# A change to a kernel

A Trainium2 kernel in raw Bass. Each change is traced through the code before it is run; then its result is given, and at the end why.

## The inputs

From the reference program:

~~~python
kernel_name = 'mk_xattn_ffn_d1_seqx_r4_72ed70'
~~~

The reference program's inputs, by name, type and shape:

~~~text
x: float32 [2, 1024, 256]
ctx_1024: float32 [2, 154, 256]
L0_xattn_Wq: float32 [256, 256]
L0_xattn_bq: float32 [256]
L0_xattn_Wkv: float32 [256, 512]
L0_xattn_bkv: float32 [512]
L0_xattn_Wo: float32 [256, 256]
L0_xattn_bo: float32 [256]
L0_ffn_Wg: float32 [256, 8]
L0_ffn_bg: float32 [8]
L0_ffn_W1: float32 [8, 256, 1024]
L0_ffn_b1: float32 [8, 1024]
L0_ffn_W2: float32 [8, 1024, 256]
L0_ffn_b2: float32 [8, 256]
~~~

## The kernel

This version passes the check below. Parts that the changes do not touch are left out, as marked.

~~~python
import math
from contextlib import ExitStack
import numpy as np
import concourse.bass as bass
from concourse import mybir
P = 128
B, NQ, NK, D = 2, 1024, 154, 256
H, DH = 16, 16
E, F = 8, 1024
NT = B * NQ // P
DC = D // P
HG = 4
G = H // HG
GK = HG * NK
PAIR = 2 * NK
FLAT = H * NK
NC = -(-FLAT // P)
NU = NC // 4
DV = DH + 1
FC = F // P
LIST = B * NQ + P
NBLK = (2 * B * NQ - E) // P + E
SPARE = NBLK - 2 * B * NQ // P
XROWS = E * LIST + SPARE * P
ROW = 2 * D + 8
BIASES = 2 + HG + 4
UNITS = E * 4
EPS = 1e-5
KINK = NQ - NK
SX, SW = 2.0**8, 2.0**8
SCALE = 1 / math.sqrt(DH)
SQ, SK = 2.0**6 * SCALE, 2.0**8
SCTX = 2.0**6
S_SCORE = 2.0**14
S_ROW = 2.0**6
S_P, S_V, S_H = 2.0**8, 2.0**8, 2.0**6
SLOPES = [2.0 ** (-8.0 * (h + 1) / H) for h in range(H)]
C_ID, C_KINK, C_MASK = 0, P, P + 2 * NK
C_SLOPE = C_MASK + 2 * NC
C_IOTA = C_SLOPE + G
C_BLK = C_IOTA + E
C_HALF = C_BLK + NBLK
C_MINUS = C_HALF + 1
C_SW = C_MINUS + 1
C_ROW = C_SW + 1
C_KPOS = C_ROW + HG
C_END = C_KPOS + NK
H_ID, H_TRI, H_ONE = 0, P, 2 * P
H_ROW, H_BV, H_BASE, H_END = 3 * P, 4 * P, 5 * P, 5 * P + E
def group_of_unit(v):
    return (min(4 * P * (v + 1), FLAT) - 1) // GK
def constants():
    c = np.zeros((P, C_END), np.float32)
# ... lines 54 to 58 left out
    for ch in range(NC):
        f = ch * P + np.arange(P)
        h = f // NK
        first = ch * P // NK
        c[:, C_MASK + 2 * ch] = (h == first) & (f < FLAT)
        c[:, C_MASK + 2 * ch + 1] = (h == first + 1) & (f < FLAT)
    for j in range(HG):
        for g in range(G):
# ... lines 67 to 69 left out
    c[:, C_IOTA:C_IOTA + E] = np.arange(E)
    c[:, C_BLK:C_BLK + NBLK] = np.arange(NBLK)
    c[:, C_HALF] = -0.5
    c[:, C_MINUS] = -1.0
# ... lines 74 to 85 left out
    ids[:, NT] = 2 * B * NQ + np.arange(P)
    return c, h, ids
def program(nc, x, ctx_in, wq, bq, wkv, bkv, wo, bo, wg, bg, w1, b1, w2, b2, c32_in, c16_in, ids_in, out):
    f32, f16, i32, u32 = mybir.dt.float32, mybir.dt.float16, mybir.dt.int32, mybir.dt.uint32
    ALU = mybir.AluOpType
    ACT = mybir.ActivationFunctionType
    AX = mybir.AxisListType
    ds = bass.ds
    xlist = nc.dram_tensor("xlist", [XROWS, ROW // 2], i32, kind="Internal").ap()
    out_rows = out.rearrange("b n d -> (b n) d")
    x_rows = x.rearrange("b n d -> (b n) d")
    with ExitStack() as ctx:
        def sb(name, shape, dt):
            return ctx.enter_context(nc.sbuf_tensor(name, shape, dt))
        def sem(name):
            return ctx.enter_context(nc.semaphore(name))
        c32 = sb("c32", [P, C_END], f32)
        c16 = sb("c16", [P, H_END], f16)
        ids = sb("ids", [P, NT + 1], i32)
        wts = sb("wts", [P, E, 4, 2048], f16)
        stage = sb("stage", [P, 2, 1024], f32)
        b1T = sb("b1T", [P, E * FC], f32)
        pad_rows = sb("pad_rows", [P, ROW], f16)
        sched_f = sb("sched_f", [P, 3, NBLK + 1], f32)
        sched_i = sb("sched_i", [1, 2, NBLK + 1], i32)
        cnt_f = sb("cnt_f", [P, 6, E], f32)
        cnt_i = sb("cnt_i", [P, 3, E], i32)
# ... lines 113 to 161 left out
        def borrow(e, words16):
            n = e - (E - 2)
            at[n] += words16
            assert at[n] <= 8192
            return wts[:, e, :, :].rearrange("p a k -> p (a k)")[:, at[n] - words16:at[n]]
        def scratch(words16):
            return borrow(E - 2, words16)
        def late(words16):
            return borrow(E - 1, words16)
        wqa = late(2 * DC * H * 32).rearrange("p (s c h d) -> p s c h d", s=2, c=DC, h=H)
        xn = late(2 * D).bitcast(f32)
# ... lines 173 to 191 left out
        ps = ctx.enter_context(nc.psum_tensor("ps", [P, 8, 512], f32))
# ... lines 193 to 199 left out
        S = {n: sem(n) for n in """c_in ctx_in w_in bias_in z_bias z_pad z_cum z_kbd z_set padid x_in0 x_in1 xb_in0 xb_in1 list_init
# ... lines 201 to 205 left out
            cum_d rk_ps ohr_d pos_d gates tail_d scat0 scat1
            cnt_ps sched sched_done n_done pads b2_in
            xt_in0 xt_in1 xt_in2 xt_in3 xT_ps_d xT_done h_ps_d h_done hh_hi hh_lo y_ps_d yb_d wa_d wb_d ex_d y_done added""".split()}
        s = type("Sems", (), S)
        def wait(eng, semaphore, value):
            if not isinstance(value, int) or value > 0:
                eng.wait_ge(semaphore, value)
        def wait_alone(eng, semaphore, value):
            if not isinstance(value, int):
                eng.wait_ge(semaphore, value).then_inc(s.apart, 1)
            elif value > 0:
                eng.wait_ge(semaphore, value)
        def per_tile(i, par, each):
            return each * (i // 2) if isinstance(i, int) else each // 2 * (i - par)
        def turns(turn, loop):
            for i in range(-3, 5):
                turn(i, i % 2)
            with loop(5, 11, 2) as i:
                turn(i, 1)
                turn(i + 1, 0)
            for i in range(11, NT + 3):
                turn(i, i % 2)
        def tile(t):
            return t if not isinstance(t, int) or 0 <= t < NT else None
        def stages(i):
            return [tile(i + n) for n in (3, 2, 1, 0, -1, -2, -3)]
        def upto(t):
            return min(max(t + 1, 0), NT) if isinstance(t, int) else t + 1
        def first_row(i, par):
            return (i % B) * NQ + (i // B) * P if isinstance(i, int) else par * NQ + (i - par) * (P // B)
        def weight_units(i):
            if not isinstance(i, int):
                return []
            return {-3: range(0, 4), -2: range(4, 8), -1: range(8, 12), 14: range(28, 30), 16: range(30, 32)}.get(
                i, range(12 + 2 * i, 14 + 2 * i) if 0 <= i < 5 else range(2 * i, 2 * i + 2) if 11 <= i < 14 else [])
        def units_at(i, slot):
            units = list(weight_units(i))
            return units[slot:slot + 1] if len(units) > 2 else units[slot // 2:slot // 2 + 1] if slot in (1, 3) else []
        def by_pool(u):
            return u >= 12 and u % 2 == 1
        def unit_place(u, lo):
            if u % 4 < 2:
                return wts[:, u // 4, lo, (u % 2) * 1024:(u % 2 + 1) * 1024].rearrange("p (c k) -> p c k", c=4)
            return wts[:, u // 4, 2 + u % 2, :].rearrange("p (c s d) -> p c s d", c=4, s=2)[:, :, lo, :]
        def staged(u):
            return stage[:, u % 2, :].rearrange("p (c k) -> p c k", c=4)
        def per_block(t, slot):
            return 16 * (t // 4) if isinstance(t, int) else 4 * (t - slot)
        def blocks(step, loop, first):
            for t in range(first, 3):
                step(t, t % 4)
            with loop(3, NBLK - 7, 4) as t:
                for n in range(4):
                    step(t + n, (3 + n) % 4)
            for t in range(NBLK - 4, NBLK):
                step(t, t % 4)
        block = ctx.enter_context(nc.Block())
        @block.sync
        def _(sp):
            sp.dma_start(c32[:], c32_in).then_inc(s.c_in, 16)
            sp.dma_start(ctx_main, ctx_in[:, 0:P, :].rearrange("b k d -> k b d")).then_inc(s.ctx_in, 16)
            sp.dma_start(ctx_tail, ctx_in[:, P:NK, :].rearrange("b k d -> k b d")).then_inc(s.ctx_in, 16)
            sp.dma_start(c16[:], c16_in).then_inc(s.c_in, 16)
            sp.dma_start(ids[:], ids_in).then_inc(s.c_in, 16)
            sp.dma_start(wkv_raw, wkv.rearrange("(c p) n -> p c n", p=P)).then_inc(s.w_in, 16)
            sp.dma_start(wq_raw, wq.rearrange("(c p) n -> p c n", p=P)).then_inc(s.w_in, 16)
            sp.dma_start(wo_raw, wo.rearrange("(c p) n -> p c n", p=P)).then_inc(s.w_in, 16)
            sp.dma_start(wg_raw, wg.rearrange("(c p) n -> p c n", p=P)).then_inc(s.w_in, 16)
            sp.dma_start(bvf[0:1, :], bkv[D:2 * D].rearrange("(o n) -> o n", o=1)).then_inc(s.bias_in, 16)
            sp.dma_start(b1_raw, b1.rearrange("e (c p) -> (e c) p", p=P)).then_inc(s.bias_in, 16)
            sp.wait_ge(s.z_bias, 1)
            with nc.allow_non_contiguous_dma(reason="bias columns"):
                for j in range(HG):
                    part = slice(32 * j, 32 * j + DH)
                    sp.dma_start(kbias[part, :], bkv[0:D].rearrange("(g j d) -> j d g", j=HG, d=DH)[j]).then_inc(s.bias_in, 16)
            sp.dma_start(bq_bc, bq.rearrange("(o n) -> o n", o=1).to_broadcast([P, D])).then_inc(s.bias_in, 16)
            sp.dma_start(bk_bc, bkv[0:D].rearrange("(o n) -> o n", o=1).to_broadcast([P, D])).then_inc(s.bias_in, 16)
            sp.dma_start(bo_bc[:], bo.rearrange("(o n) -> o n", o=1).to_broadcast([P, D])).then_inc(s.bias_in, 16)
            sp.dma_start(bg_bc[:], bg.rearrange("(o n) -> o n", o=1).to_broadcast([P, E])).then_inc(s.bias_in, 16)
            def load_a(i, par):
                wait_alone(sp, s.xn_done, i - 1)
                sp.dma_start(xa[:, par, :], x_rows[ds(first_row(i, par), P), :]).then_inc(S[f"x_in{par}"], 16)
            def store(i, par):
                wait_alone(sp, s.x2_done, i + 1)
                sp.dma_start(out_rows[ds(first_row(i, par), P), :], xb[:, par, :]).then_inc(S[f"x2_out{par}"], 16)
            def load_b(i, par):
                wait_alone(sp, s.xn2_done, i - 1)
                wait_alone(sp, S[f"x2_out{par}"], per_tile(i, par, 16))
                sp.dma_start(xb[:, par, :], x_rows[ds(first_row(i, par), P), :]).then_inc(S[f"xb_in{par}"], 16)
            def load_w(u):
                e, n = u // 4, u % 2
                wait(sp, S[f"w_lo{n}"], u // 2)
                if u % 4 < 2:
                    sp.dma_start(stage[:, n, :], w1[e, n * P:(n + 1) * P, :]).then_inc(S[f"w_stage{n}"], 16)
                else:
                    sp.dma_start(stage[:, n, :].rearrange("p (c d) -> p c d", c=4),
                                 w2[e].rearrange("(c p) d -> p c d", p=P)[:, 4 * n:4 * n + 4, :]).then_inc(S[f"w_stage{n}"], 16)
# ... lines 303 to 308 left out
            def turn(i, par):
                f1, f2, sc, mt, b1, b2, b3 = stages(i)
                if isinstance(i, int) and i == 11:
                    for u in weight_units(i):
                        load_w(u)
                if tile(i + 4) is not None:
                    load_a(i + 4, par)
                if b2 is not None:
                    store(b2, par)
                if mt is not None:
                    load_b(mt, par)
                if isinstance(i, int):
                    for u in ([2, 3] if i == -3 else []) + list(weight_units(i + 1) if i != 10 else []):
                        load_w(u)
            turns(turn, sp.Fori)
            sp.wait_ge(s.scat0, 16 * NT)
            sp.wait_ge(s.scat1, 16 * NT)
            sp.wait_ge(s.list_init, 16 * SPARE)
            sp.wait_ge(s.n_done, 1)
            for e in range(E):
                n = sp.value_load(cnt_i[0:1, 0, e:e + 1], min_val=0, max_val=B * NQ)
                sp.dma_start(xlist[ds(n + e * LIST, P), :], pad_rows[:].bitcast(i32)).then_inc(s.pads, 16)
            sp.wait_ge(s.pads, 16 * E)
            sp.wait_ge(s.sched_done, 1)
            def load_block(t, slot):
                r = sp.value_load(sched_i[0:1, 0, ds(t, 1)], min_val=0, max_val=XROWS - P)
                wait_alone(sp, s.xT_ps_d, t - 3)
                wait_alone(sp, s.ex_d, t - 3)
                sp.dma_start(block_rows[slot].bitcast(i32), xlist[ds(r, P), :]).then_inc(S[f"xt_in{slot}"], 16)
            blocks(lambda t, slot: load_block(t + 4, slot) if not isinstance(t, int) or t + 4 < NBLK else None, sp.Fori, -4)
            sp.wait_ge(s.added, 16 * NBLK)
        @block.gpsimd
        def _(pool):
            pool.memset(kbias[:], 0.0).then_inc(s.z_bias, 1)
            pool.memset(pad_rows[:], 0.0).then_inc(s.z_pad, 1)
            pool.memset(cum[:], 0.0).then_inc(s.z_cum, 1)
            pool.wait_ge(s.c_in, 48)
            pool.wait_ge(s.z_pad, 1)
            pool.tensor_copy(pad_rows[:, 2 * D:2 * D + 2].bitcast(i32), ids[:, NT:NT + 1]).then_inc(s.padid, 1)
            def rstd(i, rs, done, ve_sem):
                pool.wait_ge(ve_sem, i + 1)
                pool.tensor_tensor(rs[:, 1:2], rs[:, 0:1], c32[:, C_HALF:C_HALF + 1], ALU.pow).then_inc(done, 1)
            def scale_w(u):
                pool.wait_ge(s.w_stage1, 16 * (u // 2 + 1))
                pool.tensor_tensor(stage[:, 1, :], stage[:, 1, :], c32[:, C_SW:C_SW + 1].to_broadcast([P, 1024]), ALU.mult).then_inc(s.w_scaled, 1)
            def split_w_lo(u):
                pool.wait_ge(s.w_hi, u + 1)
                pool.tensor_tensor(unit_place(u, 1), staged(u), unit_place(u, 0), ALU.subtract).then_inc(s.w_lo1, 1)
            def weights_of(i, q):
                words = rows[:, q, 2 * D:ROW]
                z, zsum = e8[:, 1:2], small[:, 1:2]
                wait_alone(pool, s.e8_d, i + 1)
                pool.tensor_scalar(small[:, 2:3], zsum, 1e-8, 1.0, ALU.mult, ALU.add).then_inc(s.gates, 1)
                pool.wait_ge(s.gates, 4 * i + 1)
                pool.tensor_tensor(small[:, 3:4], small[:, 2:3], z, ALU.add).then_inc(s.gates, 1)
# ... lines 364 to 367 left out
                pool.tensor_copy(words[:, 2:4].bitcast(f32), mi[:, 0:1]).then_inc(s.tail_d, 1)
                pool.tensor_copy(words[:, 0:2].bitcast(i32), ids[:, ds(i, 1)]).then_inc(s.tail_d, 1)
                pool.wait_ge(s.gates, 4 * i + 4)
                pool.tensor_tensor(words[:, 4:6].bitcast(f32), small[:, 4:5], words[:, 6:8].bitcast(f32), ALU.subtract).then_inc(s.tail_d, 1)
            def dispatch(i, q):
                wait_alone(pool, s.xs_lo, i + 1)
                wait_alone(pool, s.tail_d, 3 * (i + 1))
                wait_alone(pool, s.pos_d, i + 1)
                for c in range(2):
                    pool.indirect_dma_start(
                        out=xlist, out_offset=bass.IndirectOffsetOnAxis(ap=pos[:, q, c:c + 1], axis=0),
                        in_=rows[:, q, :].bitcast(i32), in_offset=None).then_inc(S[f"scat{q}"], 16)
# ... lines 380 to 389 left out
                if b3 is not None:
                    weights_of(b3, 1 - par)
                if f1 is not None:
                    rstd(f1, rs1, s.rstd1, s.ve1_d)
                if b2 is not None:
                    pool.wait_ge(s.xs_hi, b2 + 1)
                    pool.tensor_tensor(rows[:, par, D:2 * D], xn2[:], rows[:, par, 0:D], ALU.subtract).then_inc(s.xs_lo, 1)
                for u in units:
                    split_w_lo(u)
                if b3 is not None:
                    dispatch(b3, 1 - par)
            pool.wait_ge(s.bias_in, 16 * BIASES)
            turns(turn, pool.Fori)
            pool.wait_ge(s.s_ps, G * NT)
            for e in range(E):
                pool.dma_start(b2bc[:, e * D:(e + 1) * D], b2[e:e + 1, :].to_broadcast([P, D])).then_inc(s.b2_in, 16)
            pool.wait_ge(s.x2_out0, 8 * NT)
            pool.wait_ge(s.x2_out1, 8 * NT)
            def add_block(t, slot):
                wait_alone(pool, s.y_done, t + 1)
                wait_alone(pool, s.added, 16 * t)
                pool.indirect_dma_start(
                    out=out_rows, out_offset=bass.IndirectOffsetOnAxis(ap=row_id[:, slot:slot + 1], axis=0),
                    in_=ysb[slot % 2][:], in_offset=None, bounds_check=B * NQ - 1, oob_is_err=False,
                    compute_op=ALU.add).then_inc(s.added, 16)
            blocks(add_block, pool.Fori, 0)
            pool.wait_ge(s.added, 16 * NBLK)
        @block.scalar
        def _(act):
            act.wait_ge(s.z_kbd, 1)
            for b in range(B):
                for g in range(G):
                    n = b * G + g
                    act.wait_ge(s.k_row, n + 1)
                    for j in range(HG):
                        part = slice(32 * j, 32 * j + 32)
                        last = nc.scalar.copy(kbd[part, 0, b, g, j * NK:(j + 1) * NK], k32[n % 2][part, :])
                    last.then_inc(s.k_hi, 1)
            def split_w_hi(u):
                if by_pool(u):
                    act.wait_ge(s.w_scaled, (u - 12) // 2 + 1)
                else:
                    act.wait_ge(S[f"w_stage{u % 2}"], 16 * (u // 2 + 1))
                if u == UNITS - 4:
                    act.wait_ge(s.q_ps, NT)
                if u == UNITS - 2:
                    act.wait_ge(s.m_done, NU * NT)
                nc.scalar.activation(unit_place(u, 0), staged(u), ACT.Copy, scale=1.0 if by_pool(u) else SW).then_inc(s.w_hi, 1)
            def pt_hi(i, v, par):
                act.wait_ge(s.t_ps, i * NU + v + 1)
                wait(act, s.m_done, (i - 1) * NU + v + 1)
                nc.scalar.copy(pt[:, v, 0, :], pt_ps[(v + par) % 2]).then_inc(s.pt_hi, 1)
            def exps(i, g):
                act.wait_ge(s.nb_d, i * G + g + 1)
                wait(act, s.t_ps, (i - 1) * NU + min((g + 1) * GK - 1, FLAT - 1) // 512 + 1)
                for j in range(HG):
                    last = nc.scalar.activation(probs[:, (g * HG + j) * NK:(g * HG + j + 1) * NK],
                                                score_ps[g % 2][:, j // 2, (j % 2) * NK:(j % 2 + 1) * NK],
                                                ACT.Exp, bias=nb[:, g, j:j + 1], scale=1.0 / S_SCORE)
                last.then_inc(s.p_done, 1)
            def turn(i, par):
# ... lines 451 to 455 left out
                for slot in range(5):
# ... lines 457 to 464 left out
                        exps(sc, slot - 1)
                    if b1 is not None and slot == 2:
                        act.wait_ge(s.oT_ps, b1 + 1)
                        wait(act, s.pr_ps, b1)
                        nc.scalar.copy(oT[:, 0, :], misc[:, 0:D]).then_inc(s.oT_hi, 1)
                    if b3 is not None and slot == 2:
                        act.wait_ge(s.nm_d, b3 + 1)
                        wait(act, s.tail_d, 3 * b3)
                        nc.scalar.activation(e8[:], m8[:], ACT.Exp, bias=small[:, 0:1], accum_out=small[:, 1:2]).then_inc(s.e8_d, 1)
                    if f2 is not None and slot == 3:
                        act.wait_ge(s.xnT_ps, f2 + 1)
                        wait(act, s.q_ps, f2)
                        nc.scalar.copy(xnT[:, 0, :], misc[:, 0:D]).then_inc(s.xnT_hi, 1)
                    if b2 is not None and slot == 3:
                        act.wait_ge(s.xn2_done, b2 + 1)
                        wait(act, S[f"scat{par}"], per_tile(b2, par, 32))
                        nc.scalar.copy(rows[:, par, 0:D], xn2[:]).then_inc(s.xs_hi, 1)
            turns(turn, act.Fori)
            act.wait_ge(s.sched_done, 1)
            act.wait_ge(s.b1T_done, 1)
            act.wait_ge(s.o_norm, NT)
            def copy_rows(t, par):
                act.wait_ge(s.xT_ps_d, t + 1)
                wait(act, s.h_ps_d, 2 * (t - 1))
                nc.scalar.copy(xT[par], xT_ps[par]).then_inc(s.xT_done, 1)
            def gelu_block(t, par):
                e = act.value_load(sched_i[0:1, 1, ds(t, 1)], min_val=0, max_val=E - 1)
                for m in range(2):
                    act.wait_ge(s.h_ps_d, 2 * t + m + 1)
                    wait(act, s.hh_lo, 2 * (t - 1))
                    for f in range(4):
                        c = 4 * m + f
                        last = nc.scalar.activation(h32[par][:, c * P:(c + 1) * P], h_ps[par][m][:, f * P:(f + 1) * P],
                                                    ACT.Gelu_apprx_tanh, bias=b1T[:, ds(e * FC + c, 1)], scale=1.0 / (SX * SW))
                    last.then_inc(s.h_done, 1)
            def step(t, slot):
                if not isinstance(t, int) or t + 2 < NBLK:
                    copy_rows(t + 2, slot % 2)
                if not isinstance(t, int) or 0 <= t + 1 < NBLK:
                    gelu_block(t + 1, 1 - slot % 2)
            blocks(step, act.Fori, -2)
        @block.vector
        def _(dve):
            def split(dst, src, scale, inc=None):
                dve.tensor_scalar(dst(0), src, scale, None, ALU.mult).then_inc(s.wsplit_hi, 1)
                count[0] += 1
                dve.wait_ge(s.wsplit_hi, count[0])
                dve.scalar_tensor_tensor(out=dst(1), in0=src, scalar=scale, in1=dst(0), op0=ALU.mult,
                                         op1=ALU.subtract).then_inc(s.wsplit, 1)
            count = [0]
            dve.memset(kbd[:].bitcast(u32), 0).then_inc(s.z_kbd, 1)
            dve.memset(wka.bitcast(u32), 0).then_inc(s.z_set, 1)
            dve.memset(wqa.bitcast(u32), 0).then_inc(s.z_set, 1)
            dve.memset(probs[:, FLAT:NC * P], 0.0).then_inc(s.z_set, 1)
            dve.wait_ge(s.z_set, 3)
            dve.wait_ge(s.w_in, 64)
            for c in range(DC):
                split(lambda w: wka[:, w, c, :, 0:DH], wkv_raw[:, c, 0:D].rearrange("p (h d) -> p h d", h=H), SW)
            for c in range(DC):
                split(lambda w: wva[:, w, c, :], wkv_raw[:, c, D:2 * D], SW)
            dve.wait_ge(s.ctxT_ps, 1)
            for c in range(DC):
                for b in range(B):
                    src = ps[:, 2 * c + b, 0:NK].unsqueeze(1).to_broadcast([P, 2, NK])
                    split(lambda w: ctxT[:, w, c, b, :].rearrange("p (r k) -> p r k", r=2), src, SCTX)
            dve.wait_ge(s.bias_in, 16 * BIASES)
            for n in range(DC + 1):
                src = wkv_raw[:, n, 0:D] if n < DC else bk_bc
                dve.tensor_tensor(prod, src, bq_bc, ALU.mult).then_inc(s.k_fold, 1)
                dve.wait_ge(s.k_fold, 2 * n + 1)
                dve.tensor_reduce(rec[:], prod.rearrange("p (h d) -> p h d", h=H), AX.X, ALU.add).then_inc(s.k_fold, 1)
                dve.wait_ge(s.k_fold, 2 * n + 2)
                if n < DC:
                    split(lambda w: wka[:, w, n, :, DH], rec[:], S_ROW * SCALE * SW / SK)
                    dve.wait_ge(s.wsplit, count[0])
            dve.tensor_tensor(prod[:, 0:H].rearrange("p (g j) -> p g j", g=G), rec[:].rearrange("p (g j) -> p g j", g=G),
# ... lines 541 to 546 left out
            dve.scalar_tensor_tensor(out=kbias[:], in0=fold[:], scalar=S_ROW * SCALE, in1=kbias[:], op0=ALU.mult,
                                     op1=ALU.add).then_inc(s.k_fold, 1)
            split(lambda w: bvr[0:1, w * D:(w + 1) * D], bvf[0:1, :], 2.0**7)
            for c in range(DC):
                split(lambda w: wqa[:, w, c, :, 0:DH], wq_raw[:, c, :].rearrange("p (h d) -> p h d", h=H), SW)
            split(lambda w: wos[:, w, :, :], wo_raw, SW)
            split(lambda w: wgs[:, w, :, :], wg_raw, SW)
            dve.wait_ge(s.b1T_ps, 1)
            dve.tensor_copy(b1T[:], o_ps[:, 0:E * FC]).then_inc(s.b1T_done, 1)
            dve.wait_ge(s.k_fold, 2 * DC + 6)
            def k_affine(n):
                b, g = n // G, n % G
                dve.wait_ge(s.k_ps, n + 1)
                wait(dve, s.k_lo, n - 1)
                wait(dve, s.k_hi, n - 1)
                dve.tensor_scalar(k32[n % 2], k_bank[n % 2][:, 0:NK], SK / (SCTX * SW), kbias[:, g:g + 1], ALU.mult, ALU.add).then_inc(s.k_aff, 1)
                dve.wait_ge(s.k_aff, n + 1)
                dve.scalar_tensor_tensor(out=k32[n % 2], in0=c32[:, C_KPOS:C_KPOS + NK], scalar=c32[:, C_SLOPE + g:C_SLOPE + g + 1],
                                         in1=k32[n % 2], op0=ALU.mult, op1=ALU.add).then_inc(s.k_row, 1)
            def k_low(n):
                b, g = n // G, n % G
                dve.wait_ge(s.k_hi, n + 1)
                for j in range(HG):
                    part, cols = slice(32 * j, 32 * j + 32), slice(j * NK, (j + 1) * NK)
                    last = dve.tensor_tensor(kbd[part, 1, b, g, cols], k32[n % 2][part, :], kbd[part, 0, b, g, cols], ALU.subtract)
                last.then_inc(s.k_lo, 1)
# ... lines 573 to 594 left out
            def pt_lo(i, v, par):
                dve.wait_ge(s.pt_hi, i * NU + v + 1)
                dve.tensor_tensor(pt[:, v, 1, :], pt_ps[(v + par) % 2], pt[:, v, 0, :], ALU.subtract).then_inc(s.pt_lo, 1)
            def split_w_lo(i, slot):
                for u in units_at(i, slot):
                    if not by_pool(u):
                        dve.wait_ge(s.w_hi, u + 1)
                        dve.scalar_tensor_tensor(out=unit_place(u, 1), in0=staged(u), scalar=SW, in1=unit_place(u, 0),
                                                 op0=ALU.mult, op1=ALU.subtract).then_inc(S[f"w_lo{u % 2}"], 1)
            def maxima(i, g):
                two_banks = score_ps[g % 2]
                dve.wait_ge(s.s_ps, i * G + g + 1)
                if isinstance(i, int) and i >= NT - 4:
                    tail = i // 2 - (NT // 2 - 2)
                    for j in range(HG):
                        cols = two_banks[:, j // 2, (j % 2) * NK:(j % 2 + 1) * NK]
                        dve.scalar_tensor_tensor(out=cols, in0=c32[:, C_KINK + tail * NK:C_KINK + (tail + 1) * NK],
                                                 scalar=2.0 * SLOPES[g * HG + j] * S_SCORE, in1=cols,
                                                 op0=ALU.mult, op1=ALU.add).then_inc(s.kink, 1)
                    dve.wait_ge(s.kink, ((i - (NT - 4)) * G + g + 1) * HG)
                dve.tensor_reduce(mx[:, g, :], two_banks[:, :, 0:PAIR].rearrange("p a (j k) -> p a j k", j=2), AX.X, ALU.max).then_inc(s.mx_d, 1)
            def exp_bias(i, g):
                dve.wait_ge(s.mx_d, i * G + g + 1)
                dve.tensor_scalar(nb[:, g, :], mx[:, g, :], -1.0 / S_SCORE, math.log(S_P), ALU.mult, ALU.add).then_inc(s.nb_d, 1)
            def turn(i, par):
# ... lines 620 to 649 left out
                if b3 is not None:
                    wait_alone(dve, s.lg_d, b3 + 1)
                    wait_alone(dve, s.e8_d, b3)
                    dve.max(m8[:], lg[:]).then_inc(s.m8_d, 1)
                if b1 is not None:
                    dve.wait_ge(s.rec_d, b1 + 1)
# ... lines 656 to 714 left out
                if b3 is not None:
                    dve.wait_ge(s.ohr_d, b3 + 1)
                    wait(dve, S[f"scat{p1}"], per_tile(b3, p1, 32))
                    with nc.allow_low_precision(reason="whole numbers below 2^24"):
                        dve.tensor_reduce(pos[:, p1, :], ohr[:], AX.X, ALU.add).then_inc(s.pos_d, 1)
                if sc is not None:
# ... lines 721 to 734 left out
            dve.wait_ge(s.z_cum, 1)
            turns(turn, dve.Fori)
            n_sched = [0]
            def then(ins):
                n_sched[0] += 1
                ins.then_inc(s.sched, 1)
                dve.wait_ge(s.sched, n_sched[0])
# ... lines 742 to 745 left out
            then(dve.tensor_copy(cnt_i[:, 1, :], cnt_f[:, 0, :]))
            then(dve.tensor_single_scalar(cnt_i[:, 2, :], cnt_i[:, 1, :], 7, ALU.arith_shift_right))
            then(dve.tensor_copy(cnt_f[:, 1, :], cnt_i[:, 2, :]))
            src = 1
            for n, step in enumerate((1, 2, 4)):
                then(dve.tensor_copy(cnt_f[:, 2 + n, 0:step], cnt_f[:, src, 0:step]))
                then(dve.tensor_tensor(cnt_f[:, 2 + n, step:E], cnt_f[:, src, step:E], cnt_f[:, src, 0:E - step], ALU.add))
                src = 2 + n
            blk = c32[:, C_BLK:C_BLK + NBLK]
            before, expert, start = (sched_f[:, n, 0:NBLK] for n in range(3))
            for e in range(E):
                if e == 0:
                    then(dve.tensor_scalar(expert, blk, cnt_f[:, 4, e:e + 1], None, ALU.is_ge))
                    then(dve.tensor_scalar(start, expert, cnt_f[:, 1, e:e + 1], None, ALU.mult))
                else:
                    then(dve.tensor_scalar(before, blk, cnt_f[:, 4, e:e + 1], None, ALU.is_ge))
                    then(dve.tensor_tensor(expert, expert, before, ALU.add))
                    then(dve.scalar_tensor_tensor(out=start, in0=before, scalar=cnt_f[:, 1, e:e + 1], in1=start, op0=ALU.mult, op1=ALU.add))
            then(dve.tensor_tensor(before, blk, start, ALU.subtract))
            then(dve.tensor_scalar(before, before, float(P), None, ALU.mult))
            then(dve.scalar_tensor_tensor(out=start, in0=expert, scalar=float(LIST), in1=before, op0=ALU.mult, op1=ALU.add))
            then(dve.tensor_scalar(before, expert, float(E - 1), None, ALU.min))
            then(dve.tensor_copy(sched_i[0:1, 0, 0:NBLK], start[0:1, :]))
            dve.tensor_copy(sched_i[0:1, 1, 0:NBLK], before[0:1, :]).then_inc(s.sched_done, 1)
            dve.wait_ge(s.b2_in, 16 * E)
            def split_h(t, m, par):
                cols = slice(m * 512, (m + 1) * 512)
                dve.wait_ge(s.h_done, 2 * t + m + 1)
                wait(dve, s.y_ps_d, t - 1)
                dve.tensor_scalar(hh[par][:, 0, cols], h32[par][:, cols], S_H, None, ALU.mult).then_inc(s.hh_hi, 1)
                dve.wait_ge(s.hh_hi, 2 * t + m + 1)
                dve.scalar_tensor_tensor(out=hh[par][:, 1, cols], in0=h32[par][:, cols], scalar=S_H, in1=hh[par][:, 0, cols],
                                         op0=ALU.mult, op1=ALU.subtract).then_inc(s.hh_lo, 1)
            def extract(t, slot):
                dve.wait_ge(S[f"xt_in{slot}"], per_block(t, slot) + 16)
                wait(dve, s.y_done, t - 3)
                dve.scalar_tensor_tensor(out=wsel[:, slot, 0:1], in0=pay[slot][:, 1:2], scalar=sched_f[:, 1, ds(t, 1)],
                                         in1=pay[slot][:, 2:3], op0=ALU.is_equal, op1=ALU.mult).then_inc(s.wa_d, 1)
                wait(dve, s.added, 16 * (t - 3))
                dve.tensor_copy(row_id[:, slot:slot + 1], pay[slot][:, 0:1].bitcast(i32)).then_inc(s.wb_d, 1)
                dve.wait_ge(s.wa_d, t + 1)
                dve.tensor_tensor(wsel[:, slot, 1:2], wsel[:, slot, 0:1], pay[slot][:, 3:4], ALU.add).then_inc(s.ex_d, 1)
            def weigh(t, slot):
                e = dve.value_load(sched_i[0:1, 1, ds(t, 1)], min_val=0, max_val=E - 1)
                par = slot % 2
                dve.wait_ge(s.y_ps_d, t + 1)
                wait(dve, s.added, 16 * (t - 1))
                dve.scalar_tensor_tensor(out=ysb[par][:], in0=y_ps[par][:, 0:D], scalar=1.0 / (S_H * SW), in1=b2bc[:, ds(e * D, D)],
                                         op0=ALU.mult, op1=ALU.add).then_inc(s.yb_d, 1)
                dve.wait_ge(s.yb_d, 2 * t + 1)
                dve.scalar_tensor_tensor(out=ysb[par][:], in0=y_ps[par][:, D:2 * D], scalar=1.0 / (S_H * SW), in1=ysb[par][:],
                                         op0=ALU.mult, op1=ALU.add).then_inc(s.yb_d, 1)
                dve.wait_ge(s.yb_d, 2 * t + 2)
                dve.wait_ge(s.ex_d, t + 1)
                dve.tensor_scalar(ysb[par][:], ysb[par][:], wsel[:, slot, 1:2], None, ALU.mult).then_inc(s.y_done, 1)
            def step(t, slot):
                ahead = not isinstance(t, int) or 0 <= t + 1 < NBLK
                if ahead:
                    split_h(t + 1, 0, 1 - slot % 2)
                if not isinstance(t, int) or t + 2 < NBLK:
                    extract(t + 2, (slot + 2) % 4)
                if not isinstance(t, int) or t >= 0:
                    weigh(t, slot)
                if ahead:
                    split_h(t + 1, 1, 1 - slot % 2)
            blocks(step, dve.Fori, -2)
        @block.tensor
        def _(pe):
            def mm(out_, lhsT, rhs, start, stop, skip=False):
                return nc.tensor.matmul(out_, lhsT, rhs, start=start, stop=stop, skip_group_check=skip)
            THREE = ((0, 0), (0, 1), (1, 0))
            pe.wait_ge(s.c_in, 48)
            pe.wait_ge(s.ctx_in, 32)
            for c in range(DC):
                for b in range(B):
                    cols = slice(c * P, (c + 1) * P)
                    nc.tensor.transpose(ps[:, 2 * c + b, 0:P], ctx_main[:, b, cols], ident)
                    last = nc.tensor.transpose(ps[:, 2 * c + b, P:NK], ctx_tail[:, b, cols], ident[0:NK - P, 0:NK - P])
            last.then_inc(s.ctxT_ps, 1)
            pe.wait_ge(s.bias_in, 16 * BIASES)
            nc.tensor.transpose(o_ps[:, 0:E * FC], b1_raw, ident[0:E * FC, 0:E * FC]).then_inc(s.b1T_ps, 1)
            pe.wait_ge(s.wsplit, 10)
            for b in range(B):
                for g in range(G):
                    n = b * G + g
                    dst = k_bank[n % 2]
                    wait(pe, s.k_aff, n - 1)
                    for c in range(DC):
                        for a, z in THREE:
                            last = mm(dst[:, 0:NK], wka[:, a, c, g * HG:(g + 1) * HG, :].rearrange("p h d -> p (h d)"),
                                      ctxT[:, z, c, b, 0:NK], c == 0 and (a, z) == (0, 0), c == 1 and (a, z) == (1, 0))
                    last.then_inc(s.k_ps, 1)
            pe.wait_ge(s.wsplit, 11)
            for b in range(B):
                wait(pe, s.v_done, 2 * b)
                for ch in range(NC):
                    k0, h0 = ch * P % NK, ch * P // NK
                    o = (ch % (NC // 2)) * 32
                    bank = ps[:, 2 * (ch // (NC // 2)), :]
                    for o, w in ((o, 32),) if h0 + 1 < H else ((o, DH), (o + DH, DH)):
                        for c in range(DC):
                            for a, z in THREE:
# ... lines 848 to 853 left out
            def transposes(i, v, par):
                pe.wait_ge(s.p_done, i * G + group_of_unit(v) + 1)
                wait(pe, s.pt_lo, i * NU + v - 1)
                for n in range(4):
                    c = 4 * v + n
                    last = nc.tensor.transpose(pt_ps[(v + par) % 2][:, n * P:(n + 1) * P], probs[:, c * P:(c + 1) * P], ident)
                last.then_inc(s.t_ps, 1)
            def scores(i, g, par):
                pe.wait_ge(s.q_lo, i + 1)
                wait(pe, s.p_done, i * G + g - 1)
                for n in range(2):
                    for a, z in THREE:
                        last = mm(score_ps[g % 2][:, n, 0:PAIR], qs[:, par, a, g * P:(g + 1) * P],
                                  kbd[:, z, par, g, n * PAIR:(n + 1) * PAIR], (a, z) == (0, 0), (a, z) == (1, 0))
                last.then_inc(s.s_ps, 1)
            def mix(i, v, par):
# ... lines 870 to 872 left out
                for n in range(4):
                    c = 4 * v + n
                    h0 = c * P // NK
                    two = (c * P + P - 1) // NK > h0 and h0 + 1 < H
                    w = 2 * DV if two else DV
                    for a, z in THREE:
                        last = mm(o_ps[:, h0 * DV:h0 * DV + w], pt[:, v, a, n * P:(n + 1) * P],
# ... lines 880 to 882 left out
            def turn(i, par):
# ... lines 884 to 891 left out
                wait(pe, s.x2_done, upto(i - 2))
                if isinstance(i, int):
                    wait(pe, s.q_lo, min(i + 2, NT))
                if b3 is not None:
                    pe.wait_ge(s.x2T_done, b3 + 1)
# ... lines 897 to 905 left out
                if b1 is not None:
                    pe.wait_ge(s.o_norm, b1 + 1)
                    wait(pe, s.lg_d, b3 + 1 if b3 is not None else 0)
                    for c in range(DC):
                        last = nc.tensor.transpose(misc[:, c * P:(c + 1) * P], o32[:, c * P:(c + 1) * P], ident)
# ... lines 911 to 955 left out
                if b3 is not None:
                    wait(pe, s.ohr_d, b3 + 1)
                if b1 is not None or b2 is not None:
                    wait(pe, s.q_lo, upto(i + 2))
                if b2 is not None:
# ... lines 961 to 975 left out
            pe.wait_ge(s.z_cum, 1)
            turns(turn, pe.Fori)
            pe.wait_ge(s.cum_d, NT)
            mm(misc[:, 0:E], one16, cum[:, 0, :], True, True).then_inc(s.cnt_ps, 1)
            pe.wait_ge(s.sched_done, 1)
            def turn_rows(t, slot):
                pe.wait_ge(S[f"xt_in{slot}"], per_block(t, slot) + 16)
                wait(pe, s.xT_done, t - 1)
                for n in range(4):
                    last = nc.tensor.transpose(xT_ps[slot % 2][:, n * P:(n + 1) * P], xt[slot][:, n * P:(n + 1) * P], ident16)
                last.then_inc(s.xT_ps_d, 1)
            def up(t, f, w1e, par):
                m = f // 4
                if f == 0:
                    pe.wait_ge(s.xT_done, t + 1)
                    wait(pe, s.h_done, 2 * (t - 1))
                for c in range(DC):
                    for a, z in THREE:
                        last = mm(h_ps[par][m][:, (f % 4) * P:(f % 4 + 1) * P], w1e[:, a, c * F + f * P:c * F + (f + 1) * P],
                                  xT[par][:, (2 * z + c) * P:(2 * z + c + 1) * P],
                                  c == 0 and (a, z) == (0, 0), c == 1 and (a, z) == (1, 0))
                if f % 4 == 3:
                    last.then_inc(s.h_ps_d, 1)
            def down(t, c, w2e, par):
                if c == 0:
                    wait(pe, s.yb_d, 2 * (t - 1))
                if c % 4 == 0:
                    pe.wait_ge(s.hh_lo, 2 * t + c // 4 + 1)
                mm(y_ps[par], hh[par][:, 0, c * P:(c + 1) * P], w2e[:, 2 * c * D:2 * (c + 1) * D], c == 0, False)
                last = mm(y_ps[par][:, 0:D], hh[par][:, 1, c * P:(c + 1) * P], w2e[:, 2 * c * D:(2 * c + 1) * D], False, c == FC - 1)
                if c == FC - 1:
                    last.then_inc(s.y_ps_d, 1)
            pe.wait_ge(s.w_lo0, UNITS // 2)
            pe.wait_ge(s.w_lo1, UNITS // 2)
            def step(t, slot):
                if not isinstance(t, int) or t + 2 < NBLK:
                    turn_rows(t + 2, (slot + 2) % 4)
                ahead = not isinstance(t, int) or 0 <= t + 1 < NBLK
                here = not isinstance(t, int) or t >= 0
                if ahead:
                    e1 = pe.value_load(sched_i[0:1, 1, ds(t + 1, 1)], min_val=0, max_val=E - 1)
                    w1e = wts[:, ds(e1, 1), 0:2, :].rearrange("p o a k -> p (o a) k")
                if here:
                    e2 = pe.value_load(sched_i[0:1, 1, ds(t, 1)], min_val=0, max_val=E - 1)
                    w2e = wts[:, ds(e2, 1), 2:4, :].rearrange("p o a k -> p (o a k)")
                for f in range(FC):
                    if ahead:
                        up(t + 1, f, w1e, 1 - slot % 2)
                    if here:
                        down(t, f, w2e, slot % 2)
            blocks(step, pe.Fori, -2)
_NAMES = ["x", "ctx_1024", "L0_xattn_Wq", "L0_xattn_bq", "L0_xattn_Wkv", "L0_xattn_bkv", "L0_xattn_Wo", "L0_xattn_bo",
          "L0_ffn_Wg", "L0_ffn_bg", "L0_ffn_W1", "L0_ffn_b1", "L0_ffn_W2", "L0_ffn_b2"]
def kernel(**inputs):
    import concourse.bacc as bacc
    from concourse.bass_utils import run_bass_kernel_spmd
    nc = bacc.Bacc("TRN2", target_bir_lowering=False, num_devices=1)
    arrays, args = {}, []
    c32, c16, ids = constants()
    for name, a in [(n, np.ascontiguousarray(inputs[n])) for n in _NAMES] + [("c32", c32), ("c16", c16), ("ids", ids)]:
        arrays[f"in_{name}"] = a
        args.append(nc.dram_tensor(f"in_{name}", a.shape, mybir.dt.from_np(a.dtype), kind="ExternalInput").ap())
    args.append(nc.dram_tensor("out_0", (B, NQ, D), mybir.dt.float32, kind="ExternalOutput").ap())
    program(nc, *args)
    result = run_bass_kernel_spmd(nc, [arrays], core_ids=[0])
    return result.results[0]["out_0"]
~~~

## The check

Each version is built for the chip and then run in the instruction-level simulator with its race detector on. The run must end, and the outputs must be finite and agree with the reference within bounds. A version can fail by a data race, a semaphore race, a deadlock, NaN or inf, wrong values, a read of memory that it has not written, or a refusal by the build. The simulator fills memory that was never written with NaN and refuses most reads of bytes that still belong to an earlier tile. The race detector takes semaphore waits and drains, with what follows from them, as order. Queue order serves between TensorE's matmuls and transposes, except in the row-tile case below; on another engine it does not order a compute instruction's write after an earlier compute instruction's read, whatever the distance. It also counts as data races, when nothing orders them, two engines on one PSUM bank and 32-partition quadrant, reads included; two matmuls from different row tiles of one tiling mode into one bank and quadrant; and two Pool instructions in which different Q7 cores both read or both write the same 16 partitions, the cores being counted from each operand's start partition. A wait on an engine's compute instruction covers its earlier compute instructions. Most reads of SBUF or PSUM bytes last written under another tensor's name are refused, padding included.

## Change 1, to the kernel above

~~~diff
--- before.py
+++ after.py
@@ -251,14 +251,21 @@
             return stage[:, u % 2, :].rearrange("p (c k) -> p c k", c=4)
         def per_block(t, slot):
             return 16 * (t // 4) if isinstance(t, int) else 4 * (t - slot)
-        def blocks(step, loop, first):
-            for t in range(first, 3):
-                step(t, t % 4)
-            with loop(3, NBLK - 7, 4) as t:
-                for n in range(4):
-                    step(t + n, (3 + n) % 4)
-            for t in range(NBLK - 4, NBLK):
-                step(t, t % 4)
+        def experts(eng, t, n):
+            first = max(t, 0) if isinstance(t, int) else t
+            n = min(t + n, NBLK) - first if isinstance(t, int) else n
+            _, values = nc.values_load_multi_w_load_instructions(sched_i[0:1, 1, ds(first, n)], engines=[eng.engine],
+                                                                 min_val=0, max_val=E - 1)
+            return [None] * (first - t if isinstance(t, int) else 0) + list(values)
+        def blocks(step, eng, first, ahead=None):
+            def group(t, n, slot):
+                known = None if ahead is None else experts(eng, t, n + ahead)
+                for k in range(n):
+                    step(t + k, (slot + k) % 4, *([] if ahead is None else [known[k:]]))
+            group(first, 3 - first, first % 4)
+            with eng.Fori(3, NBLK - 7, 4) as t:
+                group(t, 4, 3)
+            group(NBLK - 4, 4, 3)
         block = ctx.enter_context(nc.Block())
         @block.sync
         def _(sp):
@@ -335,7 +342,7 @@
                 wait_alone(sp, s.xT_ps_d, t - 3)
                 wait_alone(sp, s.ex_d, t - 3)
                 sp.dma_start(block_rows[slot].bitcast(i32), xlist[ds(r, P), :]).then_inc(S[f"xt_in{slot}"], 16)
-            blocks(lambda t, slot: load_block(t + 4, slot) if not isinstance(t, int) or t + 4 < NBLK else None, sp.Fori, -4)
+            blocks(lambda t, slot: load_block(t + 4, slot) if not isinstance(t, int) or t + 4 < NBLK else None, sp, -4)
             sp.wait_ge(s.added, 16 * NBLK)
         @block.gpsimd
         def _(pool):
@@ -412,7 +419,7 @@
                     out=out_rows, out_offset=bass.IndirectOffsetOnAxis(ap=row_id[:, slot:slot + 1], axis=0),
                     in_=ysb[slot % 2][:], in_offset=None, bounds_check=B * NQ - 1, oob_is_err=False,
                     compute_op=ALU.add).then_inc(s.added, 16)
-            blocks(add_block, pool.Fori, 0)
+            blocks(add_block, pool, 0)
             pool.wait_ge(s.added, 16 * NBLK)
         @block.scalar
         def _(act):
@@ -487,8 +494,7 @@
                 act.wait_ge(s.xT_ps_d, t + 1)
                 wait(act, s.h_ps_d, 2 * (t - 1))
                 nc.scalar.copy(xT[par], xT_ps[par]).then_inc(s.xT_done, 1)
-            def gelu_block(t, par):
-                e = act.value_load(sched_i[0:1, 1, ds(t, 1)], min_val=0, max_val=E - 1)
+            def gelu_block(t, e, par):
                 for m in range(2):
                     act.wait_ge(s.h_ps_d, 2 * t + m + 1)
                     wait(act, s.hh_lo, 2 * (t - 1))
@@ -497,12 +503,12 @@
                         last = nc.scalar.activation(h32[par][:, c * P:(c + 1) * P], h_ps[par][m][:, f * P:(f + 1) * P],
                                                     ACT.Gelu_apprx_tanh, bias=b1T[:, ds(e * FC + c, 1)], scale=1.0 / (SX * SW))
                     last.then_inc(s.h_done, 1)
-            def step(t, slot):
+            def step(t, slot, e):
                 if not isinstance(t, int) or t + 2 < NBLK:
                     copy_rows(t + 2, slot % 2)
                 if not isinstance(t, int) or 0 <= t + 1 < NBLK:
-                    gelu_block(t + 1, 1 - slot % 2)
-            blocks(step, act.Fori, -2)
+                    gelu_block(t + 1, e[1], 1 - slot % 2)
+            blocks(step, act, -2, 1)
         @block.vector
         def _(dve):
             def split(dst, src, scale, inc=None):
@@ -768,6 +774,7 @@
             then(dve.tensor_copy(sched_i[0:1, 0, 0:NBLK], start[0:1, :]))
             dve.tensor_copy(sched_i[0:1, 1, 0:NBLK], before[0:1, :]).then_inc(s.sched_done, 1)
             dve.wait_ge(s.b2_in, 16 * E)
+            dve.wait_ge(s.sched_done, 1)
             def split_h(t, m, par):
                 cols = slice(m * 512, (m + 1) * 512)
                 dve.wait_ge(s.h_done, 2 * t + m + 1)
@@ -785,8 +792,7 @@
                 dve.tensor_copy(row_id[:, slot:slot + 1], pay[slot][:, 0:1].bitcast(i32)).then_inc(s.wb_d, 1)
                 dve.wait_ge(s.wa_d, t + 1)
                 dve.tensor_tensor(wsel[:, slot, 1:2], wsel[:, slot, 0:1], pay[slot][:, 3:4], ALU.add).then_inc(s.ex_d, 1)
-            def weigh(t, slot):
-                e = dve.value_load(sched_i[0:1, 1, ds(t, 1)], min_val=0, max_val=E - 1)
+            def weigh(t, e, slot):
                 par = slot % 2
                 dve.wait_ge(s.y_ps_d, t + 1)
                 wait(dve, s.added, 16 * (t - 1))
@@ -798,17 +804,17 @@
                 dve.wait_ge(s.yb_d, 2 * t + 2)
                 dve.wait_ge(s.ex_d, t + 1)
                 dve.tensor_scalar(ysb[par][:], ysb[par][:], wsel[:, slot, 1:2], None, ALU.mult).then_inc(s.y_done, 1)
-            def step(t, slot):
+            def step(t, slot, e):
                 ahead = not isinstance(t, int) or 0 <= t + 1 < NBLK
                 if ahead:
                     split_h(t + 1, 0, 1 - slot % 2)
                 if not isinstance(t, int) or t + 2 < NBLK:
                     extract(t + 2, (slot + 2) % 4)
                 if not isinstance(t, int) or t >= 0:
-                    weigh(t, slot)
+                    weigh(t, e[0], slot)
                 if ahead:
                     split_h(t + 1, 1, 1 - slot % 2)
-            blocks(step, dve.Fori, -2)
+            blocks(step, dve, -2, 0)
         @block.tensor
         def _(pe):
             def mm(out_, lhsT, rhs, start, stop, skip=False):
@@ -1007,23 +1013,21 @@
                     last.then_inc(s.y_ps_d, 1)
             pe.wait_ge(s.w_lo0, UNITS // 2)
             pe.wait_ge(s.w_lo1, UNITS // 2)
-            def step(t, slot):
+            def step(t, slot, e):
                 if not isinstance(t, int) or t + 2 < NBLK:
                     turn_rows(t + 2, (slot + 2) % 4)
                 ahead = not isinstance(t, int) or 0 <= t + 1 < NBLK
                 here = not isinstance(t, int) or t >= 0
                 if ahead:
-                    e1 = pe.value_load(sched_i[0:1, 1, ds(t + 1, 1)], min_val=0, max_val=E - 1)
-                    w1e = wts[:, ds(e1, 1), 0:2, :].rearrange("p o a k -> p (o a) k")
+                    w1e = wts[:, ds(e[1], 1), 0:2, :].rearrange("p o a k -> p (o a) k")
                 if here:
-                    e2 = pe.value_load(sched_i[0:1, 1, ds(t, 1)], min_val=0, max_val=E - 1)
-                    w2e = wts[:, ds(e2, 1), 2:4, :].rearrange("p o a k -> p (o a k)")
+                    w2e = wts[:, ds(e[0], 1), 2:4, :].rearrange("p o a k -> p (o a k)")
                 for f in range(FC):
                     if ahead:
                         up(t + 1, f, w1e, 1 - slot % 2)
                     if here:
                         down(t, f, w2e, slot % 2)
-            blocks(step, pe.Fori, -2)
+            blocks(step, pe, -2, 1)
 _NAMES = ["x", "ctx_1024", "L0_xattn_Wq", "L0_xattn_bq", "L0_xattn_Wkv", "L0_xattn_bkv", "L0_xattn_Wo", "L0_xattn_bo",
           "L0_ffn_Wg", "L0_ffn_bg", "L0_ffn_W1", "L0_ffn_b1", "L0_ffn_W2", "L0_ffn_b2"]
 def kernel(**inputs):
~~~

### Trace

1. The diff, hunk by hunk.
- Setup: `experts` is new; it reads `sched_i[0:1, 1, ds(first, n)]` into registers. `blocks` now takes the engine and an optional `ahead`, and forms three groups.
- SP and Pool: the calls become `blocks(..., sp, -4)` and `blocks(add_block, pool, 0)`, with no `ahead`.
- Scalar: `gelu_block` loses its `value_load` and takes `e[1]`; the call is `blocks(step, act, -2, 1)`.
- Vector: a `dve.wait_ge(s.sched_done, 1)` is added; `weigh` loses its `value_load` and takes `e[0]`; the call is `blocks(step, dve, -2, 0)`.
- Tensor: two `value_load` lines go; `w1e` uses `e[1]`, `w2e` uses `e[0]`; the call is `blocks(step, pe, -2, 1)`.
No data buffer, PSUM bank or increment changes.

2. Constants. NBLK = (2·2·1024 − 8)//128 + 8 = 4088//128 + 8 = 31 + 8 = 39. `sched_i` is [1, 2, 40]. The written part of row 1 is `sched_i[0:1, 1, 0:NBLK]`, columns 0 to 38; column 39 is never written.

3. Do the new groups visit the same blocks in the same slots? The loop `Fori(3, 32, 4)` takes t = 3, 7, ..., 31, which covers 3 to 34.
- With first = −2, `group(-2, 5, 2)` gives t = −2, −1, 0, 1, 2 and slots 2, 3, 0, 1, 2. The old `t % 4` gives the same.
- With first = −4, `group(-4, 7, 0)` gives −4 to 2 and slots 0, 1, 2, 3, 0, 1, 2.
- With first = 0, there are three steps in slots 0, 1, 2.
- In the loop, `group(t, 4, 3)` gives slots 3, 0, 1, 2, equal to `(3 + n) % 4`.
- The tail `group(35, 4, 3)` gives 35 to 38 in 3, 0, 1, 2, and 35 % 4 = 3.
Semaphore counts computed from t and slot are therefore unchanged, `per_block` included.

4. Does every caller receive the right arguments? With `ahead is None`, `*([] if ahead is None else ...)` adds nothing, so SP's two-argument lambda and `add_block(t, slot)` fit, and `known` is not indexed. With `ahead` set, one list is added, and all three `step` functions now take `(t, slot, e)`. `ahead` inside the steps of Vector and Tensor is a local name and does not reach back into `blocks`.

5. Is the list aligned at the head, for Scalar and Tensor (`ahead` = 1)? `experts(eng, -2, 6)`: first = max(−2, 0) = 0, n = min(4, 39) − 0 = 4, so columns 0 to 3 are loaded. The result is two `None` and four values; entry k is block −2 + k.
- k = 0, t = −2: t + 1 = −1 fails `0 <= t + 1`, so no entry is used.
- k = 1, t = −1: e[1] = known[2] = block 0, which is t + 1. Tensor has `here` false, so e[0] = None is not touched.
- k = 2, t = 0: e[0] = known[2] = block 0 and e[1] = block 1.
- k = 4, t = 2: e[0] = known[4] = block 2 and e[1] = known[5] = block 3, the last of six entries.

6. Middle trip: t is a register value, so `first = t` and n stays 5. `[None] * 0` adds nothing. At k = 0 with t = 15, e[0] is block 15 and e[1] block 16. At k = 3, e[0] = known[3] = block 18 and e[1] = known[4] = block 19. The last trip, t = 31, reads columns 31 to 35, all written and inside 40.

7. Tail: `experts(eng, 35, 5)` gives n = min(40, 39) − 35 = 4, columns 35 to 38. At t = 38, e = known[3:] has length one. Is e[1] evaluated? Scalar's call, with its argument, sits under `0 <= t + 1 < NBLK`, and 39 < 39 is false. Tensor's `w1e` sits under `if ahead`, false as well. `up` uses `w1e` only under the same test. No index error arises, and column 39 stays unread.

8. Vector, `ahead` = 0: the head gives n = min(−2 + 5, 39) = 3, columns 0 to 2, after two `None`. At t = 0 (k = 2), e[0] = known[2] = block 0; at t = 2, known[4] = block 2. `weigh` runs only for t ≥ 0. In the loop, four values cover t to t + 3; in the tail, 35 to 38. These match the old `ds(t, 1)`.

9. Is the earlier read ordered after the writer? Row 1 is written by `dve.tensor_copy(sched_i[0:1, 1, 0:NBLK], before[0:1, :]).then_inc(s.sched_done, 1)`.
- Scalar has `act.wait_ge(s.sched_done, 1)` and Tensor `pe.wait_ge(s.sched_done, 1)`, both ahead of their `blocks` calls.
- On Vector, the old load came after `split_h` had waited on `h_done`, which follows from Scalar's and Tensor's waits. The new load stands at the head of the group, before any such wait. A load on Vector's own queue right behind the copy would be exposed: the Trainium skill says that the automatic DRAIN after every Vector op does not make a same-engine read-after-write safe. The added `dve.wait_ge(s.sched_done, 1)` is placed before `blocks` and closes this.
`sched_i` has no later writer, so the reads leave no write-after-read.

10. Could the extra wait be ambiguous or hang? `sched_done` gets its one increment from an instruction already issued on Vector, whose inputs are completed by `then`. The value never falls again and no other increment exists. Vector reaches 1 by itself. No wait was deleted: the removed `value_load` lines carried none.

11. Do the Scalar and Tensor loads now run at a harmful place? They need only row 1. Data waits such as `xT_ps_d`, `h_ps_d`, `hh_lo`, `w_lo0`, `w_lo1` and `y_ps_d` stay in front of the instructions that use them. Weights were already covered by `pe.wait_ge(s.w_lo0, UNITS // 2)` and its twin.

12. Are registers a hazard? Up to five expert values are live for a group, in place of one or two. The instructions using them are issued in program order within the group, and the next trip's load comes after them on the same sequencer, so an index cannot change under a use. Whether the builder has registers for five values plus the derived addresses is not settled by the Trainium skill; five is a modest number.

13. Is the load call legal? The operand is int32, shape [1, n], one partition, SBUF, with n between 3 and 5; the bounds 0 and E − 1 hold because row 1 is `min(expert, E - 1)` of a count from 0 up. `nc` calls inside engine blocks are in use already (`nc.scalar.copy`). The call returns a pair, of which the second is listed; the printed lines do not show its definition.

14. Forecast. Slots, block numbers, list offsets and column bounds agree on all three engines at head, middle and tail. The riskiest new access is Vector's load of `sched_i` row 1 at the start of the first group, straight after its own write; `dve.wait_ge(s.sched_done, 1)` closes it. The remaining doubt is the builder's handling of the multi-value load and its registers. A pass is expected.

Verdict before the run: it passes the check (chance of passing: 88 in 100).

### Result

The version passed the check.

## Why change 1 passed

A near version failed with a data race:

~~~text
RaceCondition: Single-core race (core 0)
READ(sched_i) without proper synchronization with prior op WRITE(sched_i) which is DVE instruction #813, but this READ is only synchronized with DVE instructions through #812.
Prior Instruction I-4297 : DVE TensorCopy wait:S[sched]>=38 out=[dt.int32@sched_i_set+40:[[80, 1], [1, 39]]] in=[dt.float32@sched_f_set:[[120, 1], [1, 39]]]  update:S[sched_done]++1
Current Instruction I-4302 : DVE TensorLoad wait:S[b2_in]>=128 out=[R[DVE_tmp_load_sched_i_4299], R[DVE_tmp_load_sched_i_4300], R[DVE_tmp_load_sched_i_4301]] in=[dt.int32@sched_i_set+40:[[80, 1], [1, 3]]] 
Prior Instruction Traceback:
  File 
~~~

From that version to this one:

~~~diff
--- before.py
+++ after.py
@@ -775,4 +775,5 @@
             dve.tensor_copy(sched_i[0:1, 1, 0:NBLK], before[0:1, :]).then_inc(s.sched_done, 1)
             dve.wait_ge(s.b2_in, 16 * E)
+            dve.wait_ge(s.sched_done, 1)
             def split_h(t, m, par):
                 cols = slice(m * 512, (m + 1) * 512)
~~~

The place most likely to break is Vector's first load of `sched_i` row 1. The change moves it from `weigh` to the head of the group, so it runs right behind `dve.tensor_copy(sched_i[0:1, 1, 0:NBLK], before[0:1, :]).then_inc(s.sched_done, 1)`, on the same engine. Before the change, `weigh(0)` loaded only after `split_h` had waited on `h_done`, and Scalar and Tensor both wait on `sched_done` before their block steps, so the order followed through them.

The added `dve.wait_ge(s.sched_done, 1)` restores that order directly. The near version lacks only this line. Its message names the pair: the write I-4297, `update:S[sched_done]++1`, and the read I-4302, a TensorLoad of three values that waits only on `S[b2_in]>=128`. The read is synchronized with Vector through #812, while the write is #813: the earlier copies are covered by `then`, the last one is not.

The deciding rule, from the check, is that waits and drains count as order; the Trainium skill's VectorE page adds that the automatic DRAIN after every Vector op does not make a same-engine read-after-write safe.

The indices hold too: the groups load columns 0 to 2 or 0 to 3, then at most t to t + 4, then 35 to 38, all among the 39 written.

On a chip. No chip run of this version is shown, and a pass in the simulator leaves that open.

The trace in hindsight. The forecast was right. Step 9 decided it: it found that the load had moved ahead of the `h_done` wait and named the added wait as the line that closes it; the near version's message confirms this pair. The counts recompute: NBLK is 39, the tail load is 39 − 35 = 4 columns, and the last loop trip, t = 31, reads 31 to 35. The pass settles the doubts of steps 12 and 13 for this build: registers sufficed and the multi-value load was accepted. Step 13 rested on a call whose definition is not printed.

To carry over. When a register load is hoisted to the head of a group, check which waits stood between its old place and the write it reads, and on VectorE do not let queue order stand in for a semaphore wait on that write.
